# A change to a kernel

A Trainium2 kernel in raw Bass. Each change is traced through the code before it is run; then its result is given, and at the end why.

## The inputs

From the reference program:

~~~python
kernel_name = 'mk_adaln_attn_ffn_d1_seqx_r4_40bc87'
~~~

The reference program's inputs, by name, type and shape:

~~~text
x: float32 [64, 64, 1024]
cond_128: float32 [64, 128]
fside_S_0: float32 [64]
L0_cond_W0: float32 [128, 128]
L0_cond_b0: float32 [128]
L0_cond_W1: float32 [128, 128]
L0_cond_b1: float32 [128]
L0_cond_W2: float32 [128, 8]
L0_cond_b2: float32 [8]
L0_cond_weight: float32 [8, 64, 64, 1]
L0_cond_bias_k: float32 [8, 64]
L0_attn_Wq: float32 [1024, 32, 32]
L0_attn_bq: float32 [32, 32]
L0_attn_Wk: float32 [1024, 32, 1]
L0_attn_bk: float32 [32, 1]
L0_attn_Wv: float32 [1024, 32, 1]
L0_attn_bv: float32 [32, 1]
L0_cond2_weight: float32 [64, 16, 9]
L0_cond2_c_weight: float32 [64, 128]
L0_ffn_packed_weight: uint8 [512, 1024]
L0_ffn_scale: float32 []
L0_ffn_zero_point: float32 []
L0_ffn_bias: float32 [1024]
~~~

## The kernel

This version passes the check below. Parts that the changes do not touch are left out, as marked.

~~~python
import concourse.bass as bass
from concourse import mybir
from contextlib import ExitStack
F32 = mybir.dt.float32
F32R = mybir.dt.float32r
I32 = mybir.dt.int32
U8 = mybir.dt.uint8
U16 = mybir.dt.uint16
ALU = mybir.AluOpType
ACT = mybir.ActivationFunctionType
AX = mybir.AxisListType
P = 128
B, S, D = 64, 64, 1024
DH, NH = 32, 32
KE = 8
R = D // P
G, CG = 4, 16
TAPS, PAD = 9, 4
UB = 4
TU = 2
UT = UB * S
TN = UB // TU
NU = B // UB
NT = NU * TU
SLOTS = 16
SLICES = P // KE
W3 = 3 * DH
MW = P + 1
HALF = D // 2
ZLIM = 1000.0
NXT = 3
NXN = 3
NZ = 12
NP = NU + 1
Z_EARLY = (1, 3, 5)
HALVES = ((0, 512), (512, 1024))
LAST = ((0, 512), (512, 768), (768, 1024))
AT = {}
NCOLS = 0
for _name, _n in (("cond", B), ("w0", P), ("w1", P), ("w2", KE), ("b0", 1), ("b1", 1), ("cbias", G), ("scale", 1), ("zero", 1), ("own", 4), ("b2", KE), ("mixb", P), ("brow", W3), ("ctx", G * CG)):
    AT[_name] = slice(NCOLS, NCOLS + _n)
    NCOLS += _n
def block_program(nc, xt_in, xc_in, cols, mix_w, wq, wvk, conv_w, packed_t, xn_in, bias_in, out):
    ctx = ExitStack()
    with ctx:
        def sb(name, shape, dt=F32):
            return ctx.enter_context(nc.sbuf_tensor(name, shape, dt))
        def ps(name):
            return ctx.enter_context(nc.psum_tensor(name, [P, 512], F32))
        def sem(name):
            return ctx.enter_context(nc.semaphore(name))
        xt = sb("xt", [P, NXT, R, UT])
        xn = sb("xn", [P, NXN, TU, D])
        bias_n = sb("bias_n", [P, D])
        xc = sb("xc", [P, 2, UB, G, MW])
        o_c = sb("o_c", [P, 2, UB, G, DH])
        c_hi = sb("c_hi", [P, UB, G, MW], F32R)
        c_lo = sb("c_lo", [P, UB, G, MW], F32R)
        w3 = sb("w3", [P, R, W3])
        z_own = sb("z_own", [P, NZ - 4, TU, W3])
        qkv_bias = sb("qkv_bias", [P, TU, W3])
        top_own = sb("top_own", [P, 2, TU, DH])
        prob = sb("prob", [P, TU, DH, DH])
        k_sb = sb("k_sb", [P, 2, TU, DH])
        k_max = sb("k_max", [P, TU])
        k_min = sb("k_min", [P, TU])
        top2 = sb("top2", [P, TU, DH])
        den = sb("den", [P, TU, DH])
        rden = sb("rden", [P, TU, DH])
        o_sb = sb("o_sb", [P, 2, TU, DH])
        u_sb = sb("u_sb", [P, 2, UB * P])
        u_hi = sb("u_hi", [P, 2, R, UT], F32R)
        u_lo = sb("u_lo", [P, 2, R, UT], F32R)
        w_ffn = sb("w_ffn", [P, R, D], F32R)
        cw = sb("cw", [P, 2, G, P])
        cw_hi = sb("cw_hi", [P, 2, G, P], F32R)
        cw_lo = sb("cw_lo", [P, 2, G, P], F32R)
        mix_t = sb("mix_t", [P, NT, 2, S])
        packed = sb("packed", [P, R, HALF], U8)
        low4 = sb("low4", [P, R, HALF], U8)
        rest_hi = sb("rest_hi", [P, P], F32R)
        rest_lo = sb("rest_lo", [P, P], F32R)
        ident = sb("ident", [P, P])
        ones = sb("ones", [P, P])
        cols_sb = sb("cols_sb", [P, NCOLS])
        cond_sb, w0_sb, w1_sb, w2_sb, b0_sb, b1_sb, cbias_sb, sc, zero, own, b2_all, mixb_all, brow_all, ctx_all = (
            cols_sb[:, at] for at in AT.values())
        b2_sb = b2_all[0:B, :]
        mixb_sb = mixb_all[0:KE, :]
        brow_sb = brow_all[0:NH, :]
        att = sb("att", [B, 2, KE])
        att_s = sb("att_s", [B, 3])
        mix_bias = sb("mix_bias", [P, NT])
        u_bias = sb("u_bias", [P, G, B])
        cbs = sb("cbs", [P, G])
        zp = sb("zp", [P, 5])
        zi = sb("zi", [P, 1], I32)
        flag = sb("flag", [1, 2], I32)
        bias3 = sb("bias3", [P, W3])
        early = u_sb[:, :, :].rearrange("p i t -> p (i t)")
        ctx_sb = early[:, 0:G * P].rearrange("p (g r c) -> p g r c", g=G, r=R)
        att_r = early[0:B, G * P:G * P + P].rearrange("b (q k) -> b q k", k=KE)
        h_sb = early[:, 5 * P:6 * P].rearrange("p (n b) -> p n b", n=2)
        att_t = early[:, 6 * P:8 * P].rearrange("p (s b) -> p s b", s=4)
        wq_home = [xt[:, 1, :, :].rearrange("p r t -> p (r t)")] + [xn[:, c, :, :].rearrange("p t l -> p (t l)") for c in range(3)]
        def wq_at(r):
            return wq_home[r // 2][:, r % 2 * D:r % 2 * D + D]
        def wq_piece(n):
            return (n, (0, DH)) if n < R - 1 else (R - 1, ((0, DH // 2), (DH // 2, DH))[n - R + 1])
        z_late = low4[:, :, :].rearrange("p r q -> p (r q)").bitcast(F32)[:, 0:4 * TU * W3].rearrange("p (a t w) -> p a t w", a=4, t=TU)
        wvk_home = prob[:, 1, 0:16, :].rearrange("p (r q) e -> p r (q e)", r=R)
        mixw = prob[:, 0, 0:8, :].rearrange("p d e -> p (d e)").rearrange("p (q i) -> p q i", i=S)
        p_f = [ps("p_f0"), ps("p_f1")]
        p_conv = [ps("p_conv0"), ps("p_conv1")]
        p_ut = [ps("p_ut0"), ps("p_ut1")]
        p_sm = [ps("p_sm0"), ps("p_sm1")]
        p_mixed = p_ut + p_f
        def mixed():
            return p_sm[1][:, 0:TU * W3].rearrange("p (t w) -> p t w", t=TU)
        def qv(a):
            return p_sm[0][:, a % 2 * 2 * TU * DH:(a % 2 + 1) * 2 * TU * DH].rearrange("p (t w) -> p t w", t=TU)
        def z_ps(a):
            return p_f[1][:, 0:TU * W3] if a in Z_EARLY else p_sm[1][:, TU * W3:2 * TU * W3]
        def z_sb(a):
            return z_own[:, a % NZ, :, :] if a % NZ < NZ - 4 else z_late[:, a % NZ - NZ + 4, :, :]
        def top():
            return p_sm[0][:, 4 * TU * DH:5 * TU * DH].rearrange("p (t d) -> p t d", t=TU)
        def top_of(a):
            return top_own[:, a, :, :] if a < 2 else top()
        def num():
            return p_sm[0][:, 5 * TU * DH:6 * TU * DH].rearrange("p (t d) -> p t d", t=TU)
        def o_val(k):
            return o_sb[:, (k // TU) % 2, k % TU, :]
        col_ps = p_sm[0][:, 6 * TU * DH:6 * TU * DH + W3]
        o_dram = nc.dram_tensor("o_dram", [NU, CG, UB * G, DH], F32).ap()
        s_small = sem("s_small")
        s_mw = sem("s_mw")
        s_wq = [sem(f"s_wq{i}") for i in range(9)]
        s_wvk = sem("s_wvk")
        s_w3vk = sem("s_w3vk")
        s_cw = sem("s_cw")
        s_ctx = sem("s_ctx")
        s_pk = sem("s_pk")
        s_x = [sem(f"s_xt{i}") for i in range(NXT)]
        s_xt_first = sem("s_xt_first")
        s_xn = [sem(f"s_xn{i}") for i in range(NXN)]
        s_bias = sem("s_bias")
        s_xc = [sem(f"s_xcl{i}") for i in range(2)]
        s_out = [sem(f"s_out{i}") for i in range(NXN)]
        s_ow = sem("s_ow")
        s_oc = [sem(f"s_oc{i}") for i in range(2)]
        s_oc_first = [sem(f"s_oc_first{t}") for t in range(TU)]
        s_ident = sem("s_ident")
        s_ones = sem("s_ones")
        s_cwh = sem("s_cwh")
        s_cwl = sem("s_cwl")
        s_pe0 = sem("s_pe0")
        s_br = sem("s_br")
        s_act0 = sem("s_act0")
        s_att = sem("s_att")
        s_mixb = sem("s_mixb")
        s_b3 = sem("s_b3")
        s_mixed = sem("s_mixed")
        s_mixt = sem("s_mixt")
        s_mixz = sem("s_mixz")
        s_w3 = sem("s_w3")
        s_col = sem("s_col")
        s_zp = sem("s_zp")
        s_cbs = sem("s_cbs")
        s_flag = sem("s_flag")
        s_rest = sem("s_rest")
        s_nib = sem("s_nib")
        s_wf = sem("s_wf")
        s_cb = sem("s_cb")
        s_ub = sem("s_ub")
        s_z = sem("s_z")
        s_zc = sem("s_zc")
        s_mix = sem("s_mix")
        s_qb = sem("s_qb")
        s_qkv = sem("s_qkv")
        s_top = sem("s_top")
        s_score = sem("s_score")
        s_sub = sem("s_sub")
        s_subp = sem("s_subp")
        s_exp = sem("s_exp")
        s_den = sem("s_den")
        s_pv = sem("s_pv")
        s_num = sem("s_num")
        s_rden = sem("s_rden")
        s_o = sem("s_o")
        s_xo = sem("s_xo")
        s_xb = sem("s_xb")
        s_add = sem("s_add")
        s_edge = sem("s_edge")
        s_ch = sem("s_ch")
        s_cl = sem("s_cl")
        s_cl1 = sem("s_cl1")
        s_conv = sem("s_conv")
        s_u = sem("s_u")
        s_ut = sem("s_ut")
        s_uh = sem("s_uh")
        s_ul = sem("s_ul")
        s_f = sem("s_f")
        s_res = sem("s_res")
        block = ctx.enter_context(nc.Block())
        Z_AT = {7: 1, 8: 2, 9: 3, 10: 4, 11: 6, 12: 7, 13: 9, 14: 10, 15: 11}
        def unit_at(d):
            return [v for v in Z_AT if Z_AT[v] == d][0]
        def unit_of(p):
            return max(p - 1, 0)
        def batches(p):
            return range(TN * p, TN * p + TN) if p < TU else range(UB)
        def added(p, g):
            n = G * p + g + 1
            return 3 * n if p < TU else 6 * G + n - G * TU if p == TU else 7 * G + 3 * (n - G * 3)
        def lowered(p, g):
            return G * p + g + 1 if p < TU else G * p + g - 1
        def rows_of(v, p, g):
            n = batches(p)
            return v[:, n[0]:n[-1] + 1, g, :]
        def parts(k):
            return LAST if k == NT - 1 else HALVES
        def ffn_ps(k, n):
            at, end = parts(k)[n]
            return (p_f[0], p_f[1], p_conv[0])[n][:, 0:end - at]
        def columns(v, p):
            return v[:, 0:len(batches(p)) * P]
        def ut_view(v, p, g):
            n = batches(p)
            return v[:, unit_of(p) % 2, :, n[0] * S:n[-1] * S + S].rearrange("p r (n g c) -> p g n r c", n=len(n), g=G)[:, g, :, :, :]
        def weights(nibble, half):
            return w_ffn[:, :, 512 * half:512 * half + 512].rearrange("p r (q e) -> p r q e", e=2)[:, :, :, nibble]
        @block.sync
        def _(eng):
            def load_x(u):
                if u == 1:
                    eng.wait_ge(s_w3, 2)
                if u >= NXT:
                    eng.wait_ge(s_z, u - NXT + 1)
                eng.dma_start(xt[:, u % NXT, :, :], xt_in[u]).then_inc(s_x[u % NXT], 16)
            def load_first(h):
                r = slice(h * R // 2, (h + 1) * R // 2)
                eng.dma_start(xt[:, 0, r, :], xt_in[0, :, r, :]).then_inc(s_xt_first if h else s_x[0], 16)
            def load_n(u):
                if u < NXN:
                    eng.wait_ge(s_w3, (4, 6, 9)[u])
                if u >= NXN:
                    eng.wait_ge(s_out[u % NXN], 32 * (u // NXN))
                eng.dma_start(xn[:, u % NXN, :, :], xn_in[u].rearrange("t p l -> p t l")).then_inc(s_xn[u % NXN], 16)
            def load_c(u):
                if u >= 2:
                    eng.wait_ge(s_cl, lowered(u - 1, G - 1))
                if u == 3:
                    eng.wait_ge(s_cl1, 2)
                eng.dma_start(xc[:, u % 2, :, :, :], xc_in[u]).then_inc(s_xc[u % 2], 16)
            def store(k):
                u, t = k // TU, k % TU
                eng.wait_ge(s_res, 2 * k + 2)
                eng.dma_start(out[u, t], xn[:, u % NXN, t, :]).then_inc(s_out[u % NXN], 16)
            def save_o(a, t):
                eng.wait_ge(s_o, TU * a + t + 1)
                eng.dma_start(o_dram[a, :, t * TN * G:(t + 1) * TN * G, :].rearrange("c k d -> k c d"), o_sb[:, a % 2, t, :]).then_inc(s_ow, 16)
            def spread_first(t):
                eng.wait_ge(s_ow, 16 * (t + 1))
                eng.dma_start(o_c[:, 0, t * TN:(t + 1) * TN, :, :].rearrange("p n g d -> p (n g d)"),
                              o_dram[0, :, t * TN * G:(t + 1) * TN * G, :].rearrange("c k d -> c (k d)").unsqueeze(0).broadcast_to([R, CG, TN * G * DH])).then_inc(s_oc_first[t], 16)
            def spread_o(a):
                eng.wait_ge(s_ow, 32 * (a + 1))
                if a >= 2:
                    eng.wait_ge(s_add, added(a - 1, G - 1))
                if a == 3:
                    eng.wait_ge(s_edge, 2)
                eng.dma_start(o_c[:, a % 2, :, :, :].rearrange("p n g d -> p (n g d)"),
                              o_dram[a].rearrange("c k d -> c (k d)").unsqueeze(0).broadcast_to([R, CG, UB * G * DH])).then_inc(s_oc[a % 2], 16)
            def load_bias():
                eng.dma_start(bias_n[:, :], bias_in).then_inc(s_bias, 16)
            def load_packed():
                eng.dma_start(packed[:, :, :], packed_t).then_inc(s_pk, 16)
            def load_conv_weights():
                eng.dma_start(cw[:, :, :, :], conv_w).then_inc(s_cw, 16)
            def load_wq(n):
                r, d = wq_piece(n)
                eng.dma_start(wq_at(r)[:, d[0] * NH:d[1] * NH], wq[:, r, d[0] * NH:d[1] * NH]).then_inc(s_wq[n], 16)
            def load_wvk():
                eng.dma_start(wvk_home, wvk).then_inc(s_wvk, 16)
# ... lines 286 to 342 left out
            for i in range(5, NU + 2):
                d = i - 2
                if i < NU:
                    save_o(i, 0)
                    save_o(i, 1)
                if i - 3 in Z_AT.values() and unit_at(i - 3) + 2 < NU:
                    load_x(unit_at(i - 3) + 2)
                if i < NU:
# ... lines 351 to 361 left out
            for n in range(NXN):
                eng.wait_ge(s_out[n], 32 * len(range(n, NU, NXN)) + (32 if n == (NU - 1) % NXN else 0))
        @block.gpsimd
        def _(eng):
# ... lines 366 to 387 left out
            def add_o(p, g):
# ... lines 389 to 393 left out
                if g == 0:
                    eng.wait_ge(s_xc[b % 2], 16 * (b // 2 + 1))
                    if b == 0:
                        eng.wait_ge(s_oc_first[p], 16)
                    else:
                        eng.wait_ge(s_oc[b % 2], 16 * ((b + 1) // 2))
                eng.tensor_tensor(x4[:, :, :, 0:3], x4[:, :, :, 0:3], o.unsqueeze(3).broadcast_to([P, n, DH, 3]), ALU.add).then_inc(s_add, 1)
# ... lines 401 to 406 left out
            def c_low(p, g):
                eng.wait_ge(s_ch, G * p + g + 1)
                if p >= TU:
                    eng.wait_ge(s_conv, G * (p - 1) + g + 1)
                eng.tensor_tensor(rows_of(c_lo, p, g), rows_of(xc[:, unit_of(p) % 2, :, :, :], p, g),
                                  rows_of(c_hi, p, g).bitcast(F32), ALU.subtract).then_inc(s_cl, 1)
            def x_bias(k):
                u = k // TU
                if k % TU == 0 and u:
                    eng.wait_ge(s_add, added(u + 1, G - 1))
                eng.wait_ge(s_xn[u % NXN], 16 * (u // NXN + 1))
                if k == 0:
                    eng.wait_ge(s_bias, 16)
                x = xn[:, u % NXN, k % TU, :]
                eng.tensor_tensor(x, x, bias_n[:, :], ALU.add).then_inc(s_xb, 1)
            def x_o(k):
                u, t = k // TU, k % TU
                eng.wait_ge(s_xb, k + 1)
                eng.wait_ge(s_o, k + 1)
                runs = xn[:, u % NXN, t, :].rearrange("p (d e) -> p d e", d=DH)
                eng.tensor_tensor(runs, runs, o_val(k).unsqueeze(2).broadcast_to([P, DH, D // DH]), ALU.add).then_inc(s_xo, 1)
            def subtract(a, t):
                eng.wait_ge(s_score, TU * a + t + 1)
                eng.wait_ge(s_top, 5 * a + 5)
                eng.tensor_tensor(prob[:, t, :, :], prob[:, t, :, :], top_own[:, a, t, :].unsqueeze(2).broadcast_to([P, DH, DH]), ALU.subtract).then_inc(s_subp, 1)
            def split_conv_weights():
                eng.wait_ge(s_cw, 16)
                eng.tensor_copy(cw_hi[:, :, :, :], cw[:, :, :, :]).then_inc(s_cwh, 1)
                eng.wait_ge(s_cwh, 1)
                eng.tensor_tensor(cw_lo[:, :, :, :], cw[:, :, :, :], cw_hi[:, :, :, :].bitcast(F32), ALU.subtract).then_inc(s_cwl, 1)
# ... lines 437 to 457 left out
            x_o(1)
            c_low(1, 2)
            add_o(2, 0)
            add_o(2, 1)
            c_low(1, 3)
            add_o(2, 2)
            add_o(2, 3)
            x_bias(2)
            x_bias(3)
            c_low(2, 2)
            x_o(2)
            x_o(3)
            c_low(2, 3)
            add_o(3, 0)
            add_o(3, 1)
            c_low(3, 0)
            add_o(3, 2)
            c_low(3, 1)
            add_o(3, 3)
            c_low(3, 2)
            x_bias(4)
            c_low(3, 3)
            x_o(4)
            x_bias(5)
            x_o(5)
            add_o(4, 0)
            add_o(4, 1)
            c_low(4, 0)
            add_o(4, 2)
            c_low(4, 1)
            add_o(4, 3)
            c_low(4, 2)
            c_low(4, 3)
            x_bias(6)
            x_o(6)
            x_bias(7)
            x_o(7)
            for p in range(5, NP):
                add_o(p, 0)
                add_o(p, 1)
                c_low(p, 0)
                add_o(p, 2)
                c_low(p, 1)
                add_o(p, 3)
                c_low(p, 2)
                c_low(p, 3)
                x_bias(TU * unit_of(p))
                x_bias(TU * unit_of(p) + 1)
                x_o(TU * unit_of(p))
                x_o(TU * unit_of(p) + 1)
        @block.scalar
        def _(eng):
            eng.dma_start(mixw, mix_w).then_inc(s_mw, 16)
            def gelu(n):
                eng.wait_ge(s_pe0, n + 1)
                eng.activation(h_sb[:, n, :], p_sm[1][:, 64 * n:64 * n + 64], ACT.Gelu, bias=(b0_sb, b1_sb)[n]).then_inc(s_act0, 1)
            def exp_att():
                eng.wait_ge(s_att, 2)
                eng.activation(att[:, 1, :], att[:, 0, :], ACT.Exp, scale=-1.0, bias=att_s[:, 0:1], accum_out=att_s[:, 1:2]).then_inc(s_act0, 1)
            def copy_vk():
                eng.wait_ge(s_wvk, 16)
                eng.activation(w3[:, :, DH:W3], wvk_home, ACT.Copy).then_inc(s_w3vk, 1)
            def mix_rows(j):
                eng.wait_ge(s_mixed, j + 1)
                if j == 0:
                    eng.wait_ge(s_mixz, 1)
                for h in range(2):
                    rows = slice(h * S, h * S + S)
                    eng.activation(mix_t[rows, :, h, CG * j:CG * j + CG],
                                   p_mixed[j][rows, :].rearrange("p (s t) -> p t s", t=NT), ACT.Copy).then_inc(s_mixt, 1)
            def convert_weights(half, part):
                eng.wait_ge(s_nib, half + 1)
                eng.wait_ge(s_zp, 5)
                eng.activation(weights(half, part), (low4, packed)[half][:, :, 256 * part:256 * part + 256], ACT.Identity, bias=zp[:, 4:5]).then_inc(s_wf, 1)
            def z_copy(a):
                eng.wait_ge(s_z, a + 1)
                if a >= NZ:
                    eng.wait_ge(s_mix, a - NZ + 1)
                if a == 0:
                    for t in range(TU):
                        ins = eng.activation(z_sb(0)[:, t, :], p_conv[t][:, 0:W3], ACT.Copy)
                    ins.then_inc(s_zc, 1)
                else:
                    eng.activation(z_sb(a).rearrange("p t w -> p (t w)"), z_ps(a), ACT.Copy).then_inc(s_zc, 1)
            def exp(a, t):
                if 0 < TU * a + t < 2 * TU:
                    eng.wait_ge(s_subp, TU * a + t)
                else:
                    eng.wait_ge(s_sub, 1 if a == 0 else TU * (a - 2) + t + 2)
                flat = prob[:, t, :, :].rearrange("p d e -> p (d e)")
                eng.activation(flat, flat, ACT.Exp, scale=float(DH) ** -0.5).then_inc(s_exp, 1)
            def c_high(p, g):
                eng.wait_ge(s_add, added(p, g))
                if p == TU and g == 0:
                    eng.wait_ge(s_edge, 2)
                if p >= TU:
                    eng.wait_ge(s_conv, G * (p - 1) + g + 1)
                eng.activation(rows_of(c_hi, p, g), rows_of(xc[:, unit_of(p) % 2, :, :, :], p, g), ACT.Copy).then_inc(s_ch, 1)
            def u_copy(p, g):
                eng.wait_ge(s_conv, G * p + g + 1)
                if G * p + g >= 2:
                    eng.wait_ge(s_ut, G * p + g - 1)
                else:
                    eng.wait_ge(s_ub, G)
                for i, n in enumerate(batches(p)):
                    bat = UB * unit_of(p) + n
                    ins = eng.activation(u_sb[:, g % 2, i * P:(i + 1) * P], p_conv[g % 2][:, i * P:(i + 1) * P], ACT.Identity,
                                         bias=u_bias[:, g, bat:bat + 1], scale=sc)
                ins.then_inc(s_u, 1)
            def u_high(p, g):
                eng.wait_ge(s_ut, G * p + g + 1)
                b = unit_of(p)
                if b >= 2:
                    eng.wait_ge(s_f, 4 * (b - 1))
                eng.activation(ut_view(u_hi, p, g), columns(p_ut[g % 2], p).rearrange("p (n r c) -> p n r c", n=len(batches(p)), r=R), ACT.Copy).then_inc(s_uh, 1)
            def bias_of_u():
                eng.wait_ge(s_cb, 1)
                eng.wait_ge(s_cbs, 1)
                for g in range(G):
                    eng.activation(u_bias[:, g, :], p_ut[0][:, B * g:B * g + B], ACT.Identity, bias=cbs[:, g:g + 1], scale=sc).then_inc(s_ub, 1)
            gelu(0)
            gelu(1)
            exp_att()
            copy_vk()
            mix_rows(0)
            mix_rows(1)
            mix_rows(2)
            mix_rows(3)
            z_copy(0)
            convert_weights(0, 0)
            convert_weights(0, 1)
            exp(0, 0)
            z_copy(1)
            bias_of_u()
            convert_weights(1, 0)
            exp(0, 1)
            c_high(0, 0)
            z_copy(2)
            exp(1, 0)
            c_high(0, 1)
            u_copy(0, 0)
            c_high(0, 2)
            u_high(0, 0)
            u_copy(0, 1)
            c_high(0, 3)
            c_high(1, 0)
            exp(1, 1)
            c_high(1, 1)
            u_copy(0, 2)
            c_high(1, 2)
            z_copy(3)
            u_high(0, 1)
            u_high(0, 2)
            z_copy(4)
            c_high(1, 3)
            u_copy(0, 3)
            u_copy(1, 0)
            u_high(0, 3)
            convert_weights(1, 1)
            u_copy(1, 1)
            u_high(1, 0)
            exp(2, 0)
            u_high(1, 1)
            z_copy(5)
            exp(2, 1)
            c_high(2, 0)
            u_copy(1, 2)
            c_high(2, 1)
            c_high(2, 2)
            u_copy(1, 3)
            z_copy(6)
            c_high(2, 3)
            u_copy(2, 0)
            u_high(1, 2)
            u_high(1, 3)
            u_copy(2, 1)
            u_high(2, 0)
            u_copy(2, 2)
            u_high(2, 1)
            u_copy(2, 3)
            z_copy(7)
            c_high(3, 0)
            u_high(2, 2)
            u_high(2, 3)
            c_high(3, 1)
            exp(3, 0)
            u_copy(3, 0)
            exp(3, 1)
            u_high(3, 0)
            c_high(3, 2)
            c_high(3, 3)
            u_copy(3, 1)
            u_high(3, 1)
            u_copy(3, 2)
            u_copy(3, 3)
            u_high(3, 2)
            exp(4, 0)
            u_high(3, 3)
            c_high(4, 0)
            z_copy(8)
            c_high(4, 1)
            exp(4, 1)
            c_high(4, 2)
            u_copy(4, 0)
            c_high(4, 3)
            u_copy(4, 1)
            u_high(4, 0)
            u_copy(4, 2)
            u_high(4, 1)
            u_copy(4, 3)
            u_high(4, 2)
            exp(5, 0)
            u_high(4, 3)
            for p in range(5, NP):
                a = unit_of(p) + 1
                c_high(p, 0)
                if a < NU:
                    exp(a, 1)
                c_high(p, 1)
                c_high(p, 2)
                if p - 2 in Z_AT.values():
                    z_copy(unit_at(p - 2))
                c_high(p, 3)
                u_copy(p, 0)
                u_copy(p, 1)
                u_high(p, 0)
                u_high(p, 1)
                u_copy(p, 2)
                u_copy(p, 3)
                u_high(p, 2)
                u_high(p, 3)
                if a + 1 < NU:
                    exp(a + 1, 0)
        @block.vector
        def _(eng):
            def logits():
                eng.wait_ge(s_small, 16)
                eng.wait_ge(s_pe0, 3)
                eng.scalar_tensor_tensor(out=att[:, 0, :], in0=p_sm[1][0:B, 128:128 + KE], scalar=-1.0, in1=b2_sb, op0=ALU.mult, op1=ALU.subtract).then_inc(s_att, 1)
                eng.wait_ge(s_att, 1)
                eng.tensor_reduce(att_s[:, 0:1], att[:, 0, :], AX.X, ALU.min).then_inc(s_att, 1)
            def normal():
                eng.wait_ge(s_act0, 3)
                eng.reciprocal(att_s[:, 2:3], att_s[:, 1:2]).then_inc(s_att, 1)
                eng.wait_ge(s_att, 3)
                eng.tensor_scalar(att_r[:, :, :], att[:, 1, :].unsqueeze(1).broadcast_to([B, SLICES, KE]), att_s[:, 2:3], None, ALU.mult).then_inc(s_att, 1)
            def slices():
                eng.wait_ge(s_pe0, 4)
                eng.tensor_tensor(att_t[:, :, :], p_sm[1][:, 192:192 + B].unsqueeze(1).broadcast_to([P, 4, B]),
                                  own.unsqueeze(2).broadcast_to([P, 4, B]), ALU.mult).then_inc(s_att, 1)
            def sum_heads(n):
                r, d = wq_piece(n)
                eng.wait_ge(s_wq[n], 16)
                eng.tensor_reduce(w3[:, r, d[0]:d[1]], wq_at(r)[:, d[0] * NH:d[1] * NH].rearrange("p (d h) -> p d h", h=NH),
                                  AX.X, ALU.add).then_inc(s_w3, 1)
            def keep_bias():
                eng.wait_ge(s_br, 1)
                eng.tensor_copy(bias3[:, :], p_sm[0][:, 0:W3]).then_inc(s_b3, 1)
            def keep_mix_bias():
                eng.wait_ge(s_pe0, 5)
                for h in range(2):
                    eng.tensor_copy(mix_bias[h * S:h * S + S, :], p_sm[1][h * S:h * S + S, 256 + h:256 + B:2]).then_inc(s_mixb, 1)
            def mark_inexact():
                eng.wait_ge(s_zp, 4)
                eng.tensor_scalar(flag[0:1, 0:1], zp[0:1, 3:4], 0.0, None, ALU.not_equal).then_inc(s_flag, 1)
            def down(v):
                return v.unsqueeze(2).broadcast_to([P, DH, DH])
            def along(v):
                return v.unsqueeze(1).broadcast_to([P, DH, DH])
            def bias_of_qkv(a):
                eng.wait_ge(s_col, 1)
                for t in range(TU):
                    eng.scalar_tensor_tensor(out=qkv_bias[:, t, :], in0=col_ps, scalar=mix_bias[:, TU * a + t:TU * a + t + 1],
                                             in1=bias3[:, :], op0=ALU.mult, op1=ALU.add).then_inc(s_qb, 1)
            def softmax_top(a):
                eng.wait_ge(s_mix, a + 1)
                if a:
                    bias_of_qkv(a)
                eng.wait_ge(s_qb, TU * (a + 1))
                q, k = qv(a)[:, :, 0:DH], k_sb[:, a % 2, :, :]
                eng.tensor_tensor(k, mixed()[:, :, 2 * DH:W3], qkv_bias[:, :, 2 * DH:W3], ALU.add).then_inc(s_qkv, 1)
                eng.tensor_tensor(qv(a), mixed()[:, :, 0:2 * DH], qkv_bias[:, :, 0:2 * DH], ALU.add).then_inc(s_qkv, 1)
                eng.wait_ge(s_qkv, 2 * a + 1)
                for dst, op in ((k_max, ALU.max), (k_min, ALU.min)):
                    eng.tensor_reduce(dst[:, :], k, AX.X, op).then_inc(s_top, 1)
                eng.wait_ge(s_qkv, 2 * a + 2)
                for n, (dst, src) in enumerate(((top(), k_max), (top2[:, :, :], k_min))):
                    eng.wait_ge(s_top, 5 * a + n + 1)
                    eng.tensor_tensor(dst, q, src[:, :].unsqueeze(2).broadcast_to([P, TU, DH]), ALU.mult).then_inc(s_top, 1)
                eng.wait_ge(s_top, 5 * a + 4)
                eng.tensor_tensor(top_of(a), top(), top2[:, :, :], ALU.max).then_inc(s_top, 1)
            def score(a, t):
                eng.wait_ge(s_qkv, 2 * a + 2)
                if a:
                    eng.wait_ge(s_num, TU * (a - 1) + t + 1)
                eng.tensor_tensor(prob[:, t, :, :], down(qv(a)[:, t, 0:DH]), along(k_sb[:, a % 2, t, :]), ALU.mult).then_inc(s_score, 1)
            def subtract(a, t):
                eng.wait_ge(s_score, TU * a + t + 1)
                eng.wait_ge(s_top, 5 * a + 5)
                eng.tensor_tensor(prob[:, t, :, :], prob[:, t, :, :], down(top_of(a)[:, t, :]), ALU.subtract).then_inc(s_sub, 1)
            def sum_exp(a, t):
                eng.wait_ge(s_exp, TU * a + t + 1)
                eng.tensor_reduce(den[:, t, :], prob[:, t, :, :], AX.X, ALU.add).then_inc(s_den, 1)
            def times_v(a, t):
                eng.wait_ge(s_den, TU * a + t + 1)
                eng.tensor_tensor(prob[:, t, :, :], prob[:, t, :, :], along(qv(a)[:, t, DH:2 * DH]), ALU.mult).then_inc(s_pv, 1)
            def sum_v(a, t):
                eng.wait_ge(s_pv, TU * a + t + 1)
                eng.tensor_reduce(num()[:, t, :], prob[:, t, :, :], AX.X, ALU.add).then_inc(s_num, 1)
            def divide(a, t):
                k = TU * a + t
                eng.reciprocal(rden[:, t, :], den[:, t, :]).then_inc(s_rden, 1)
                eng.wait_ge(s_num, k + 1)
                eng.wait_ge(s_rden, k + 1)
                if a >= 2:
                    eng.wait_ge(s_xo, TU * (a - 1))
                    eng.wait_ge(s_ow, 32 * (a - 1))
                eng.tensor_tensor(o_val(k), num()[:, t, :], rden[:, t, :], ALU.mult).then_inc(s_o, 1)
            def add_edges():
                eng.wait_ge(s_xc[1], 16)
                eng.wait_ge(s_oc[1], 16)
                for rows, at in ((slice(0, 64), 1), (slice(64, P), 0)):
                    x = xc[rows, 1, :, :, at:at + P].rearrange("p n g (d j) -> p n g d j", j=4)[:, :, :, :, 3 * at]
                    eng.tensor_tensor(x, x, o_c[rows, 1, :, :, :], ALU.add).then_inc(s_edge, 1)
            def c_low(p, g):
                eng.wait_ge(s_ch, G * p + g + 1)
                eng.wait_ge(s_conv, G * (p - 1) + g + 1)
                eng.tensor_tensor(rows_of(c_lo, p, g), rows_of(xc[:, unit_of(p) % 2, :, :, :], p, g),
                                  rows_of(c_hi, p, g).bitcast(F32), ALU.subtract).then_inc(s_cl1, 1)
            def turn_u(p, g):
                eng.wait_ge(s_u, G * p + g + 1)
                if G * p + g >= 2:
                    eng.wait_ge(s_ul, G * p + g - 1)
                eng.transpose(columns(p_ut[g % 2], p), columns(u_sb[:, g % 2, :], p)).then_inc(s_ut, 1)
            def u_low(p, g):
                eng.wait_ge(s_uh, G * p + g + 1)
                eng.tensor_tensor(ut_view(u_lo, p, g), columns(p_ut[g % 2], p).rearrange("p (n r c) -> p n r c", n=len(batches(p)), r=R),
                                  ut_view(u_hi, p, g).bitcast(F32), ALU.subtract).then_inc(s_ul, 1)
            def finish(k, half):
                eng.wait_ge(s_f, 2 * k + half + 1)
                if half == 0:
                    eng.wait_ge(s_xo, k + 1)
                    eng.wait_ge(s_xb, k + 1)
                at, end = parts(k)[half]
                x = xn[:, (k // TU) % NXN, k % TU, at:end]
                eng.tensor_tensor(x, ffn_ps(k, half), x, ALU.add).then_inc(s_res, 1)
            def attend(a, t):
                sum_exp(a, t)
                times_v(a, t)
                sum_v(a, t)
                divide(a, t)
            def scores(a):
                softmax_top(a)
                for t in range(TU):
                    score(a, t)
                    subtract(a, t)
            pairs, low = packed[:, :, :].bitcast(U16), low4[:, :, :].bitcast(U16)
            def low_nibbles():
                eng.wait_ge(s_pk, 16)
                eng.tensor_scalar(low, pairs, 0x0F0F, None, ALU.bitwise_and).then_inc(s_nib, 1)
            def high_nibbles():
                eng.wait_ge(s_nib, 1)
                eng.tensor_scalar(pairs, pairs, 4, 0x0F0F, ALU.logical_shift_right, ALU.bitwise_and).then_inc(s_nib, 1)
# ... lines 821 to 870 left out
            u_low(0, 3)
            turn_u(1, 0)
            score(2, 1)
            subtract(2, 0)
            turn_u(1, 1)
            subtract(2, 1)
            u_low(1, 0)
            add_edges()
            sum_exp(2, 0)
            c_low(2, 0)
            sum_exp(2, 1)
            times_v(2, 0)
            times_v(2, 1)
            c_low(2, 1)
            turn_u(1, 2)
            sum_v(2, 0)
            divide(2, 0)
            sum_v(2, 1)
            divide(2, 1)
            u_low(1, 1)
            u_low(1, 2)
            turn_u(1, 3)
            turn_u(2, 0)
            finish(0, 0)
            softmax_top(3)
            u_low(1, 3)
            u_low(2, 0)
            turn_u(2, 1)
            score(3, 0)
            turn_u(2, 2)
            finish(0, 1)
            subtract(3, 0)
            u_low(2, 1)
            score(3, 1)
            turn_u(2, 3)
            finish(1, 0)
            u_low(2, 2)
            u_low(2, 3)
            subtract(3, 1)
            finish(1, 1)
            sum_exp(3, 0)
            turn_u(3, 0)
            sum_exp(3, 1)
            times_v(3, 0)
            finish(2, 0)
            times_v(3, 1)
            u_low(3, 0)
            turn_u(3, 1)
            sum_v(3, 0)
            divide(3, 0)
            sum_v(3, 1)
            divide(3, 1)
            softmax_top(4)
            score(4, 0)
            finish(2, 1)
            subtract(4, 0)
            turn_u(3, 2)
            u_low(3, 1)
            score(4, 1)
            turn_u(3, 3)
            u_low(3, 2)
            finish(3, 0)
            u_low(3, 3)
            sum_exp(4, 0)
            finish(3, 1)
            times_v(4, 0)
            subtract(4, 1)
            finish(4, 0)
            sum_v(4, 0)
            sum_exp(4, 1)
            divide(4, 0)
            times_v(4, 1)
            sum_v(4, 1)
            turn_u(4, 0)
            divide(4, 1)
            finish(4, 1)
            softmax_top(5)
            turn_u(4, 1)
            u_low(4, 0)
            score(5, 0)
            u_low(4, 1)
            subtract(5, 0)
            turn_u(4, 2)
            finish(5, 0)
            turn_u(4, 3)
            u_low(4, 2)
            u_low(4, 3)
            for i in range(5, NU + 2):
                a, b, d = i, i - 1, i - 2
                if a < NU:
                    score(a, 1)
                    subtract(a, 1)
                finish(TU * d - 1, 1)
                if a < NU:
                    sum_exp(a, 0)
                    sum_exp(a, 1)
                    times_v(a, 0)
                    times_v(a, 1)
                    sum_v(a, 0)
                finish(TU * d, 0)
                if a < NU:
                    divide(a, 0)
                    sum_v(a, 1)
                    divide(a, 1)
                if a + 1 < NU:
                    softmax_top(a + 1)
                if b < NU:
                    turn_u(b + 1, 0)
                    turn_u(b + 1, 1)
                finish(TU * d, 1)
                if b < NU:
                    u_low(b + 1, 0)
                    u_low(b + 1, 1)
                if a + 1 < NU:
                    score(a + 1, 0)
                if b < NU:
                    turn_u(b + 1, 2)
                if a + 1 < NU:
                    subtract(a + 1, 0)
                if b < NU:
                    turn_u(b + 1, 3)
                    u_low(b + 1, 2)
                finish(TU * d + 1, 0)
                if b < NU:
                    u_low(b + 1, 3)
            finish(NT - 1, 1)
            finish(NT - 1, 2)
        @block.tensor
        def _(eng):
            mm = eng.matmul
            def keep_busy(n):
                for _ in range(n):
                    mm(p_f[0][:, 0:P], ones[:, :], ones[:, :], start=True, stop=True)
            copied, mixes = 0, 0
            def project(a, t):
                nonlocal copied
                if t == 0:
                    eng.wait_ge(s_x[a % NXT], 16 * (a // NXT + 1))
                    if a == 1:
                        eng.wait_ge(s_mixt, 8)
                    elif a == 2:
                        eng.wait_ge(s_mixb, 2)
                    else:
                        eng.wait_ge(s_zc, a - 1 if a <= Z_EARLY[-1] + 1 else a)
                if a not in Z_EARLY and mixes:
                    eng.wait_ge(s_qkv, 2 * mixes)
                for r in range(R):
                    last = mm(z_ps(a)[:, t * W3:(t + 1) * W3], xt[:, a % NXT, r, t * P:(t + 1) * P], w3[:, r, :], start=(r == 0), stop=(r == R - 1))
                if t == TU - 1:
                    last.then_inc(s_z, 1)
                    if a not in Z_EARLY:
                        copied = a + 1
            def mix(a):
                nonlocal mixes
                eng.wait_ge(s_zc, max(a + 1, copied))
                if a:
                    eng.wait_ge(s_qkv, 2 * a)
                else:
                    eng.wait_ge(s_mixt, 8)
                    eng.wait_ge(s_mixb, 2)
                for t in range(TU):
                    last = mm(mixed()[:, t, :], mix_t[:, TU * a + t, :, :].rearrange("p h s -> p (h s)"), z_sb(a)[:, t, :], start=True, stop=True)
                last.then_inc(s_mix, 1)
                mixes = a + 1
            def conv(p, g):
                if p == 0 and g == 0:
                    eng.wait_ge(s_cwl, 1)
                if G * p + g >= 2:
                    eng.wait_ge(s_u, G * p + g - 1)
                if p == TU and g < 2:
                    eng.wait_ge(s_cl1, g + 1)
                else:
                    eng.wait_ge(s_cl, lowered(p, g))
                n = 0
                for shift in range(2):
                    for w, src in ((cw_hi, c_hi), (cw_hi, c_lo), (cw_lo, c_hi)):
                        last = mm(columns(p_conv[g % 2], p), w[:, shift, g, :], rows_of(src, p, g)[:, :, shift:shift + P], start=(n == 0), stop=(n == 5))
                        n += 1
                last.then_inc(s_conv, 1)
            def product(k, part, r, u, **flags):
                t, (at, end) = k % TU, parts(k)[part]
                return mm(ffn_ps(k, part), u[:, (k // TU) % 2, r, t * P:(t + 1) * P], w_ffn[:, r, at:end], **flags)
            def open_bank(k, part):
                if k and part < 2:
                    eng.wait_ge(s_res, 2 * k + part - 1)
                elif part == 1:
                    eng.wait_ge(s_zc, Z_EARLY[-1] + 1)
                product(k, part, 0, u_hi, start=True, stop=False)
            def linear(k, slot):
                part, n = slot // 4, slot % 4
                if slot == 0:
                    if k == 0:
                        eng.wait_ge(s_wf, 3)
                        eng.wait_ge(s_rest, 2)
                    eng.wait_ge(s_ul, G * (k + 1 if k < TU else k // TU + 2))
                    open_bank(k, 0)
                for r in (2 * n, 2 * n + 1):
                    if r:
                        product(k, part, r, u_hi, start=False, stop=False)
                    if r < R - 1:
                        product(k, part, r, u_lo, start=False, stop=False)
                    else:
                        if part == 0:
                            if k == 0:
                                eng.wait_ge(s_wf, 4)
                            for m in range(1, len(parts(k))):
                                open_bank(k, m)
                            with eng.If(inexact != 0):
                                for q in range(R):
                                    for u in (u_hi, u_lo):
                                        for w in (rest_hi, rest_lo):
                                            for m, (at, end) in enumerate(parts(k)):
                                                mm(ffn_ps(k, m), u[:, (k // TU) % 2, q, (k % TU) * P:(k % TU) * P + P],
                                                   w[:, :].unsqueeze(1).broadcast_to([P, (end - at) // P, P]), start=False, stop=False)
                        product(k, part, r, u_lo, start=False, stop=True).then_inc(s_f, 1)
            def col_sum(r):
                eng.wait_ge(s_w3, r + 1 if r < R - 1 else R + 1)
                if r == 0:
                    eng.wait_ge(s_b3, 1)
                last = mm(col_ps, ones[:, :], w3[:, r, :], start=(r == 0), stop=(r == R - 1))
                if r == R - 1:
                    last.then_inc(s_col, 1)
            def z_first(r):
                if r == 0:
                    eng.wait_ge(s_x[0], 16)
                    eng.wait_ge(s_w3vk, 1)
                if r == R // 2:
                    eng.wait_ge(s_xt_first, 16)
                eng.wait_ge(s_w3, r + 1 if r < R - 1 else R + 1)
                for t in range(TU):
                    last = mm(p_conv[t][:, 0:W3], xt[:, 0, r, t * P:(t + 1) * P], w3[:, r, :], start=(r == 0), stop=(r == R - 1))
                if r == R - 1:
                    last.then_inc(s_z, 1)
                else:
                    col_sum(r)
            def context():
                eng.wait_ge(s_ctx, 1)
                eng.wait_ge(s_mixt, 2)
                for g in range(G):
                    last = mm(p_ut[0][:, B * g:B * g + B], ctx_sb[:, g, :, :].rearrange("p r c -> p (r c)"), cond_sb, start=True, stop=True)
                last.then_inc(s_cb, 1)
            def mlp(n):
                if n == 0:
                    eng.wait_ge(s_small, 16)
                    mm(p_sm[1][:, 0:B], w0_sb, cond_sb, start=True, stop=True).then_inc(s_pe0, 1)
                else:
                    eng.wait_ge(s_act0, n)
                if n == 1:
                    mm(p_sm[1][:, B:2 * B], w1_sb, h_sb[:, 0, :], start=True, stop=True).then_inc(s_pe0, 1)
                if n == 2:
                    mm(p_sm[1][0:B, 128:128 + KE], h_sb[:, 1, :], w2_sb, start=True, stop=True).then_inc(s_pe0, 1)
            def turn_att():
                eng.wait_ge(s_att, 4)
                eng.wait_ge(s_ident, 2)
                eng.transpose(p_sm[1][:, 192:192 + B], att_r[:, :, :].rearrange("b q k -> b (q k)"), ident[0:B, 0:B]).then_inc(s_pe0, 1)
            def bias_rows():
                eng.wait_ge(s_small, 16)
                mm(p_sm[0][:, 0:W3], ones[0:NH, :], brow_sb, start=True, stop=True).then_inc(s_br, 1)
            def mixing(n):
                if n == 0:
                    eng.wait_ge(s_att, 5)
                    eng.wait_ge(s_mw, 16)
                for j in range(4):
                    rows = slice(32 * j, 32 * j + 32)
                    for h in range(2):
                        last = mm(p_mixed[j][h * S:h * S + S, P * n:P * n + P].rearrange("p (s t) -> p s t", s=4), mixw[rows, n, :], att_t[rows, :, h::2],
                                  start=True, stop=True)
                    if n == 3:
                        last.then_inc(s_mixed, 1)
            def mixing_bias():
                eng.wait_ge(s_att, 5)
                mm(p_sm[1][:, 256:256 + B], mixb_sb, att_t[0:KE, 0, :], start=True, stop=True).then_inc(s_pe0, 1)
            inexact = None
            def read_flag():
                nonlocal inexact
                eng.wait_ge(s_flag, 1)
                inexact = eng.value_load(flag[0:1, 0:1], min_val=0, max_val=1)
            eng.wait_ge(s_ones, 1)
            keep_busy(6)
            mlp(0)
            keep_busy(2)
            mlp(1)
            keep_busy(2)
            mlp(2)
            bias_rows()
            z_first(0)
            turn_att()
            keep_busy(3)
            mixing(0)
            mixing(1)
            mixing(2)
            mixing(3)
            mixing_bias()
            read_flag()
            z_first(1)
            z_first(2)
            z_first(3)
            z_first(4)
            z_first(5)
            z_first(6)
            z_first(7)
            col_sum(7)
            mix(0)
            project(1, 0)
            project(1, 1)
            context()
            project(2, 0)
            mix(1)
# ... lines 1179 to 1296 left out
def kernel(**inputs):
# ... lines 1298 to 1300 left out
    def arr(name):
        return np.asarray(inputs[name])
# ... lines 1303 to 1314 left out
    mixb[0:KE] = np.tile(arr("L0_cond_bias_k"), (1, 2))
    brow = np.zeros((P, W3), np.float32)
    brow[0:NH, 0:DH] = arr("L0_attn_bq").T
    brow[0, DH:2 * DH] = arr("L0_attn_bv").reshape(DH)
# ... lines 1319 to 1321 left out
    def rows(v):
        return np.broadcast_to(v.reshape(1, -1), (P, v.size))
    small = {"cond": arr("cond_128").T, "w0": arr("L0_cond_W0"), "w1": arr("L0_cond_W1"), "w2": arr("L0_cond_W2"),
             "b0": arr("L0_cond_b0").reshape(P, 1), "b1": arr("L0_cond_b1").reshape(P, 1),
             "cbias": np.tile(arr("fside_S_0").reshape(G, CG).T, (R, 1)),
# ... lines 1327 to 1341 left out
    for name, a in arrays.items():
        arrays[name] = a = np.ascontiguousarray(a)
        args[name] = nc.dram_tensor(name + "_in", a.shape, mybir.dt.from_np(a.dtype), kind="ExternalInput").ap()
    args["out"] = nc.dram_tensor("out_0", (NU, TU, P, D), F32, kind="ExternalOutput").ap()
# ... lines 1346 to 1349 left out
~~~

## The check

Each version is built for the chip and then run in the instruction-level simulator with its race detector on. The run must end, and the outputs must be finite and agree with the reference within bounds. A version can fail by a data race, a semaphore race, a deadlock, NaN or inf, wrong values, a read of memory that it has not written, or a refusal by the build. The simulator fills memory that was never written with NaN and refuses most reads of bytes that still belong to an earlier tile.

## Change 1, to the kernel above

~~~diff
--- before.py
+++ after.py
@@ -32,7 +32,7 @@
 NXN = 3
 NZ = 12
 NP = NU + 1
-Z_EARLY = (1, 3, 5)
+Z_EARLY = (1, 2, 3, 4, 5)
 HALVES = ((0, 512), (512, 1024))
 LAST = ((0, 512), (512, 768), (768, 1024))
 AT = {}
@@ -120,6 +120,8 @@
         def qv(a):
             return p_sm[0][:, a % 2 * 2 * TU * DH:(a % 2 + 1) * 2 * TU * DH].rearrange("p (t w) -> p t w", t=TU)
         def z_ps(a):
+            if a in (2, 3):
+                return p_conv[a - 2][:, 0:TU * W3]
             return p_f[1][:, 0:TU * W3] if a in Z_EARLY else p_sm[1][:, TU * W3:2 * TU * W3]
         def z_sb(a):
             return z_own[:, a % NZ, :, :] if a % NZ < NZ - 4 else z_late[:, a % NZ - NZ + 4, :, :]
@@ -1008,10 +1010,14 @@
                     eng.wait_ge(s_x[a % NXT], 16 * (a // NXT + 1))
                     if a == 1:
                         eng.wait_ge(s_mixt, 8)
-                    elif a == 2:
+                    elif a in (2, 3):
+                        eng.wait_ge(s_zc, 1)
+                    elif a in (4, 5):
+                        eng.wait_ge(s_zc, 2 if a == 4 else 5)
+                    elif a == Z_EARLY[-1] + 1:
                         eng.wait_ge(s_mixb, 2)
                     else:
-                        eng.wait_ge(s_zc, a - 1 if a <= Z_EARLY[-1] + 1 else a)
+                        eng.wait_ge(s_zc, a)
                 if a not in Z_EARLY and mixes:
                     eng.wait_ge(s_qkv, 2 * mixes)
                 for r in range(R):
@@ -1035,6 +1041,8 @@
             def conv(p, g):
                 if p == 0 and g == 0:
                     eng.wait_ge(s_cwl, 1)
+                if p == 0 and g < 2:
+                    eng.wait_ge(s_zc, g + 3)
                 if G * p + g >= 2:
                     eng.wait_ge(s_u, G * p + g - 1)
                 if p == TU and g < 2:
~~~

### Trace

1. The hunks in order.
- `Z_EARLY` becomes `(1, 2, 3, 4, 5)`. It feeds `z_ps`, `project` (the `copied` update, the `s_qkv` wait and, through `Z_EARLY[-1]`, the wait of unit 6) and `open_bank` through `Z_EARLY[-1]`, which stays 5.
- `z_ps(2)` becomes `p_conv[0][:, 0:192]` and `z_ps(3)` becomes `p_conv[1][:, 0:192]`. `z_ps(4)` moves to `p_f[1]`; units 1 and 5 were there already.
- The waits of `project` at `t == 0` become: unit 1 `s_mixt` 8, units 2 and 3 `s_zc` 1, unit 4 `s_zc` 2, unit 5 `s_zc` 5, unit 6 `s_mixb` 2, later units `s_zc` a.
- `conv(0, 0)` gains a wait for `s_zc` 3, and `conv(0, 1)` a wait for `s_zc` 4. The scalar queue is not touched.

2. Shapes and operands. `TU * W3` is 2 * 96 = 192 fp32 columns, 768 bytes of a 2 KiB bank. `project(2, t)` writes `[128, 96]` at columns 96t of `p_conv[0]`, inside one bank. `z_copy(a)` for a > 0 reads `z_ps(a)` as `[128, 192]` into `z_sb(a)` of the same size. ScalarE may read PSUM, and TensorE writes it. Nothing here is illegal, and no space is added.

3. Does `project(2)` overwrite `p_conv[0]` while unit 0 is still being read? Unit 0 is written by `z_first` into `p_conv[t][:, 0:W3]`. `z_copy(0)` reads both banks and puts its increment on the second activation: `ins.then_inc(s_zc, 1)`. ScalarE is strict FIFO, and the increment on the later activation takes `s_zc` to 1. `eng.wait_ge(s_zc, 1)` covers units 2 and 3. That closes the front side of the new banks.

4. `p_f[1]` next. Unit 1 waits `s_mixt` 8, so all eight `mix_rows` activations, which read `p_mixed = p_ut + p_f`, are done. Unit 4 reuses the bank after `s_zc` 2, which is `z_copy(1)`. Unit 5 reuses it after `s_zc` 5, which is `z_copy(4)`. The first FFN product in that bank waits `s_zc` 6 through `Z_EARLY[-1] + 1`, which is `z_copy(5)`. These counts agree with one increment per `z_copy`.

5. Is `p_sm[1]` still guarded? The first unit on `p_sm[1][:, 192:384]` is now 6. `mixing_bias` left data at columns 256 to 319, which `keep_mix_bias` reads with two `s_mixb` increments; unit 6 waits `s_mixb` 2. `a not in Z_EARLY and mixes` adds `s_qkv` for the reads of `mixed()` in the same bank. `mix` waits `max(a + 1, copied)`, and since units 1 to 5 live in other banks they need not raise `copied`. For `mix(1)`, printed right after `project(2, 0)`, `copied` is still 0 and the wait is `s_zc` 2 with `s_qkv` 2. Both are needed and sufficient for its operands.

6. The back side of the new banks: does `conv(0, g)` overwrite unit 2 or 3 before it is copied? `p_conv[0]` waits `s_zc` 3 (`z_copy(2)`), and `p_conv[1]` waits `s_zc` 4 (`z_copy(3)`). As ordering of data that is right. The remaining question is whether those values can arrive, since `z_copy` runs on the scalar queue together with `u_copy`, which waits on `s_conv`.

7. The printed scalar queue, by hand, from `z_copy(0)`:
- `z_copy(0)` gives `s_zc` 1; then `convert_weights`, `exp(0, 0)`.
- `z_copy(1)` gives 2; then `bias_of_u`, `convert_weights(1, 0)`, `exp(0, 1)`, `c_high(0, 0)`.
- `z_copy(2)` gives 3; then `exp(1, 0)`, `c_high(0, 1)`.
- `u_copy(0, 0)`, waiting `s_conv` 1.
- `c_high(0, 2)`, `u_high(0, 0)`.
- `u_copy(0, 1)`, waiting `s_conv` 2.
- `c_high(0, 3)`, `c_high(1, 0)`, `exp(1, 1)`, `c_high(1, 1)`, `u_copy(0, 2)`, `c_high(1, 2)`.
- `z_copy(3)`, which would give 4.

8. The first trip. `conv(0, 0)` needs `s_zc` 3. `z_copy(2)` stands before `u_copy(0, 0)`, so it can come: `s_conv` reaches 1, `u_copy(0, 0)` runs, and so do `c_high(0, 2)` and `u_high(0, 0)`. No cycle forms at g = 0.

9. The second trip. `u_copy(0, 1)` executes `eng.wait_ge(s_conv, G * p + g + 1)`, which is 4 * 0 + 1 + 1 = 2. The second increment of `s_conv` is that of `conv(0, 1)`. `conv(0, 1)` now executes `eng.wait_ge(s_zc, g + 3)`, which is 4. At that moment `s_zc` is 3, because `z_copy(3)` lies behind `u_copy(0, 1)` on the scalar queue. A wait on a queue holds everything after it, and ScalarE is FIFO as the Trainium skill states. So `u_copy(0, 1)` waits for `conv(0, 1)`, `conv(0, 1)` waits for `z_copy(3)`, and `z_copy(3)` waits behind `u_copy(0, 1)`.

10. Can anything else raise either semaphore? Every printed increment of `s_zc` is in `z_copy`, and `open_bank` waiting 6 for `z_copy(5)` confirms one per unit. `s_conv` is raised by `last.then_inc(s_conv, 1)` in `conv` only. The order of the `conv` calls is in omitted lines, but the counts `G * p + g + 1` rest on (p, g) order. `conv(0, 2)` cannot usefully jump ahead either: with `conv(0, 1)` left behind, the count of 2 would release a copy of a bank that had not been convolved. The remaining tensor calls are in omitted lines too, and no place for `project(3)` changes the cycle, since `z_copy(3)` never reaches the head of its queue.

11. Did the passing code have this cycle? There `conv(0, 1)` waited only `s_cl` 2 (and `s_cwl` through the earlier call), and unit 3 was in `p_f[1]`. `z_copy(3)` could therefore trail `u_copy(0, 2)`. The new wait of 4 creates the edge, and the scalar order was not moved to suit.

12. Weighing. The bank reuse is ordered by the new waits, so no race is seen before the stop. The cycle among `u_copy(0, 1)`, `conv(0, 1)` and `z_copy(3)` does not depend on timing. The forecast is that the tensor and scalar queues stop at the second convolution group of the first pass and the other engines stall behind them: a deadlock.

Verdict before the run: it deadlocks (chance of passing: 3 in 100).

### Result

The version deadlocked.

~~~text
DeadlockException: Deadlock detected!
simulate(): machine quiescent with 10 timeline(s) still parked — deadlock:
  Core 0: ACT waits for PE, PE waits for ACT.
  The program has branches, so an instruction said to be still to come may never run.
  Core 0: ACT is stuck at I-1170 (EventSemaphore, just before kernel.py:566): s_conv (Sem179) is 1 and must be >= 2. PE I-3644 (Matmult, kernel.py:1055) would add 1, but comes 6 instructions after I-3638, where PE is stuck; 66 more instructions would add to it.
  Core 0: PE is stuck at I-3638 (EventSemaphore, just before kernel.py:1055): s_zc (Sem158) is 3 and must be >= 4. ACT I-1188 (Activation, kernel.py:543) would add 1, but comes 11 instructions after I-1170, where ACT is stuck; 12 more instructions would add to it.
  Core 0: DVE is stuck at I-2145 (StreamTranspose, kernel.py:793): s_u (Sem180) is 1 and must be >= 2. ACT I-1172 (Activation, kernel.py:566) would add 1, but comes 2 instructions after I-1170, where ACT is stuck; 66 more instructions would add to it.
  Core 0: PL is stuck at I-410 (TensorTensor, kernel.py:413): s_ch (Sem176) is 3 and must be >= 4. ACT I-1174 (Activation, kernel.py:557) would add 1, but comes 3 instructions after I-1170, where ACT is stuck; 64
~~~

## Trying a fix

Step 9 found this fault. ACT I-1170 is `u_copy(0, 1)`, with `s_conv` at 1 of 2; PE I-3638 is `conv(0, 1)`, with `s_zc` at 3 of 4; ACT I-1188 is `z_copy(3)`. The repair must put `z_copy(3)` before `u_copy(0, 1)`.

~~~diff
--- before.py
+++ after.py
@@ -601,4 +601,5 @@
             c_high(0, 2)
             u_high(0, 0)
+            z_copy(3)
             u_copy(0, 1)
             c_high(0, 3)
@@ -608,5 +609,4 @@
             u_copy(0, 2)
             c_high(1, 2)
-            z_copy(3)
             u_high(0, 1)
             u_high(0, 2)
~~~

`z_copy(3)` now needs only `s_z` 4 and what the stopped run already passed, so it can release `conv(0, 1)`. The order of `z_copy` calls is unchanged, so every `s_zc` count keeps its meaning. The main risk is that `project(3, 1)` stands after `conv(0, 1)` in left-out tensor lines; then the queues would stop again. A smaller risk is the wait of unit 5 for `s_zc` 5, formerly 4. A pass is more likely than not. Chance of passing: 60 in 100.

The patched version passed the check.

The pass confirms that both halves of the wait between `u_copy(0, 1)` and `conv(0, 1)` can now be met, though the patched version was not run on a chip. The patch cures the fault and keeps units 2 and 3 in `p_conv`. Compared with the passing kernel, `u_copy(0, 1)` and what follows it on the scalar queue can no longer run before unit 3 is copied; for `u_copy(0, 1)` the wait that the change put in `conv(0, 1)` already required that. The try said that the repair must put `z_copy(3)` first, which is too strong: unit 3 could also go back to `p_f[1]`, with the waits that this bank needs and no `s_zc` wait in `conv(0, 1)`, but that would take back part of the change. The forecast left open where `project(3, 1)` stands, in left-out lines; the run shows it can complete before `conv(0, 1)`.

## Why change 1 failed

A wait holds back what follows it in its engine's stream, so no call that waits for an instruction may stand ahead of the copy which that instruction needs. The Trainium skill calls ScalarE's queue strict FIFO. In the passing kernel unit 3 went to `p_f[1]` and `conv(0, 1)` had no `s_zc` wait, so the late `z_copy(3)` was harmless. A chip would hang as well (not run): no timing supplies either increment.

The trace in hindsight. The forecast of a deadlock was right, and step 9 decided it. Step 10 leaned on left-out lines for the order of the `conv` calls; the printed PE stop agrees with its reading. The patched version keeps the new bank assignment and passes, so the simulator bears out what steps 3 to 6 found about the reuse of `p_conv` and `p_f[1]`; it was not run on a chip.

To carry over. When a change moves a result into another PSUM bank and adds a wait for its evacuation, check where the evacuating copy stands in its engine's queue: nothing ahead of it there may wait for the instruction that the new wait holds back, or for one that stands behind that instruction in its own queue.
